# A change to a kernel

A Trainium2 kernel in raw Bass. Each change is traced through the code before it is run; then its result is given, and at the end why.

## The inputs

From the reference program:

~~~python
kernel_name = 'mk_xattn_ffn_d1_seqx_r4_57d4df'
~~~

The reference program's inputs, by name, type and shape:

~~~text
x: float32 [16, 112, 256]
ctx_1024: float32 [16, 375, 256]
mask_BxS2_ik0: int32 [16, 375]
L0_xattn_Wq: float32 [256, 256]
L0_xattn_bq: float32 [256]
L0_xattn_Wk: float32 [256, 256]
L0_xattn_bk: float32 [256]
L0_xattn_Wv: float32 [256, 256]
L0_xattn_bv: float32 [256]
L0_xattn_Wo: float32 [256, 256]
L0_xattn_bo: float32 [256]
L0_ffn_router_w: float32 [256, 8]
L0_ffn_w1: float32 [8, 256, 512]
L0_ffn_w2: float32 [8, 512, 256]
~~~

## The kernel

This version passes the check below. Parts that the changes do not touch are left out, as marked.

~~~python
from contextlib import ExitStack
import concourse.bass as bass
from concourse import mybir
F32 = mybir.dt.float32
F32R = mybir.dt.float32r
I32 = mybir.dt.int32
ALU = mybir.AluOpType
ACT = mybir.ActivationFunctionType
AX = mybir.AxisListType
P = 128
B, S, D = 16, 112, 256
C = 375
CP = C + 1
H, DK = 16, 16
E, F = 8, 512
KD = D // P
KF = F // P
# ... lines 18 to 21 left out
T = B * S
NT = T // P
# ... lines 24 to 26 left out
TG = 2 * P
NTG = T // TG
TOP = 2
STEPS = T * TOP // TG + E - 1
TP = T + TG
NB = 2 * STEPS
HALF_NT = NT // 2
# ... lines 34 to 41 left out
RINGS = 3
VC = 32
MAGIC = 0x5f3759df
# ... lines 45 to 51 stand in the diff
        self.i, self.off = i, off
        self.par, self.turn, self.n = off % 2, i + off // 2, 2 * i + off
        self.ring, self.lap = off % RINGS, off // RINGS
    def after(self, k):
        return Batch(self.i, self.off + k)
def xattn_moe_kernel(nc, x_rows, x_tiles, ctx_t, mask, wq_t, wk_t, wv_t, wo_t, bq, bk, bv, bo,
                     router_w, w1, w2, out):
    ctx = ExitStack()
    with ctx:
        def sem(name):
            return ctx.enter_context(nc.semaphore(name))
        base = (nc.sbuf_base + 63) // 64 * 64
        cursor = {"at": base, "top": base}
        def sb(name, shape, dt=F32):
            size = 4
            for n in shape[1:]:
                size *= n
            off = cursor["at"]
            cursor["at"] += (size + 63) // 64 * 64
# ... lines 71 to 80 stand in the diff
        bo_b = sb("bo_b", [P, D])
        bq_c = sb("bq_c", [P, KD])
        bk_c = sb("bk_c", [P, KD])
        bv_c = sb("bv_c", [P, KD])
        stats = sb("stats", [P, B, 6])
        moments = sb("moments", [P, B, 2])
        std = sb("std", [P, B])
# ... lines 88 to 97 stand in the diff
        shared = cursor["at"]
        xh = [sb(f"x_t_hi{p}", [P, KD, SG], F32R) for p in range(2)]
        xl = [sb(f"x_t_lo{p}", [P, KD, SG], F32R) for p in range(2)]
        q_end = cursor["at"]
        def expert_buffers(p):
            return (sb(f"w1_hi{p}", [P, KD, F], F32R), sb(f"w1_lo{p}", [P, KD, F], F32R),
                    sb(f"w2_hi{p}", [P, KF, D], F32R), sb(f"w2_lo{p}", [P, KF, D], F32R))
# ... lines 105 to 107 left out
        attn_start = cursor["at"]
# ... lines 109 to 137 left out
        queries_end, cursor["at"] = cursor["at"], xr_at
        ks.append(sb(f"k_stack{RINGS - 1}", [P, HALF, CP], F32R))
        qs.append(sb(f"q_stack{RINGS - 1}", [P, HALF, 2 * S], F32R))
        assert cursor["at"] <= xr_at + 4 * (B * D + KD * SG), "the last ring lies where x and the first q_hi were"
        cursor["at"] = queries_end
# ... lines 143 to 161 stand in the diff
        chosen = sb("chosen_experts", [P, TOP, NT, E])
        of_chosen = sb("of_chosen", [P, TOP, NT, E])
        both = sb("both_experts", [P, NT + 1, E], F32R)
        gcol = [sb(f"gate_col{n}", [P, NT]) for n in range(4)]
        place = sb("place", [P, TOP, NT])
        place_i = sb("place_i", [P, TOP, NT], I32)
        block_i = sb("block_of_i", [P, TOP, NT], I32)
# ... lines 169 to 181 stand in the diff
        rph = sb("router_padded_hi", [P, KD, P], F32R)
        rpl = sb("router_padded_lo", [P, KD, P], F32R)
        logits_t = [sb(f"logits_t{p}", [E, TG]) for p in range(2)]
        zeros = sb("zeros", [P, D])
        ones = sb("ones", [P, P], F32R)
        earlier = sb("earlier", [P, P], F32R)
        block_start = sb("block_start", [P, E, T // TG])
        rows_below = sb("rows_below", [P, E, E])
        step_no = sb("step_no", [1, STEPS, E])
        is_block = sb("is_block", [P, E, T // TG])
        blocks = sb("blocks", [P, E])
        blocks_to = sb("blocks_to", [P, E, E])
        block_end = sb("block_end", [P, E])
        first_row = sb("first_row", [P, E])
# ... lines 196 to 210 stand in the diff
        q_stacked = [sem(f"q_stacked{p}") for p in range(RINGS)]
        mx_stacked = [sem(f"mx_stacked{p}") for p in range(RINGS)]
        q_written = [sem(f"q_written{p}") for p in range(2)]
        bias_in, vo_bias_in, xr_first_in, xr_rest_in, x2_in, rw_in = (sem(n) for n in (
            "bias_in", "vo_bias_in", "xr_first_in", "xr_rest_in", "x2_in", "rw_in"))
        zeros_set, const_set, ident_set, filled = (sem(n) for n in (
            "zeros_set", "const_set", "ident_set", "filled"))
        wh_ready, wl_ready, rw_ready = (sem(n) for n in (
            "wh_ready", "wl_ready", "rw_ready"))
        ch_ready, cl_ready = (sem(n) for n in ("ch_ready", "cl_ready"))
        keep_in = [sem(f"keep_in{p}") for p in range(2)]
        mask_in, mask_pad, masked_set, mask_rows_ready, mask_written = (sem(n) for n in (
            "mask_in", "mask_pad", "masked_set", "mask_rows_ready", "mask_written"))
        kproj_done, kf_ready, kh_ready, kl_ready = (sem(n) for n in (
            "kproj_done", "kf_ready", "kh_ready", "kl_ready"))
        vproj_done, vx_ready = (sem(n) for n in (
            "vproj_done", "vx_ready"))
        smax_done, max_read, maxt_done, mx_ready = (sem(n) for n in (
            "smax_done", "max_read", "maxt_done", "mx_ready"))
        st_done, pf_ready, pv_done = (sem(n) for n in (
            "st_done", "pf_ready", "pv_done"))
        ot_ready, ott_done, rsum_ready, an_ready, at_done = (sem(n) for n in (
            "ot_ready", "ott_done", "rsum_ready", "an_ready", "at_done"))
        th_ready, tl_ready = (sem(n) for n in (
            "th_ready", "tl_ready"))
        stats_ready, mom_ready, std_ready, rstd_ready, xn_ready = (sem(n) for n in (
            "stats_ready", "mom_ready", "std_ready", "rstd_ready", "xn_ready"))
        xt_done, xh_ready, xl_ready = (sem(n) for n in (
            "xt_done", "xh_ready", "xl_ready"))
        qproj_done, qf_ready, qh_ready, ql_ready = (sem(n) for n in (
            "qproj_done", "qf_ready", "qh_ready", "ql_ready"))
        xb_ready, oproj_done, resid_added, chain_step, xn2_ready = (sem(n) for n in (
            "xb_ready", "oproj_done", "resid_added", "chain_step", "xn2_ready"))
        ft_done, fh_ready, fl_ready, route_done = (sem(n) for n in (
            "ft_done", "fh_ready", "fl_ready", "route_done"))
        pads_set, padded, lt_ready, logits_done = (sem(n) for n in (
            "pads_set", "padded", "lt_ready", "logits_done"))
        logits_read, shifted_ready, gate_exp = (sem(n) for n in (
            "logits_read", "shifted_ready", "gate_exp"))
        h_done, hf_ready, hh_ready, hl_ready, w1h_ready, w1l_ready, w2h_ready, w2l_ready = (sem(n) for n in (
# ... lines 251 to 268 stand in the diff
        def has(b):
            return not isinstance(b.n, int) or 0 <= b.n < B
        def is_step(t):
            return not isinstance(t.n, int) or 0 <= t.n < STEPS
        @block.sync
        def _(sp):
            def load_ctx(b):
# ... lines 276 to 278 left out
                for k in range(KD):
                    sp.dma_start(c_raw[b.par][:, k, 0:C], ctx_t[k, :, bass.ds(b.n, 1), :]
                                 .rearrange("p a n -> p (a n)")).then_inc(ctx_in[b.par], 16)
            def load_keep(b):
                if not early(b, 2):
                    sp.wait_ge(kf_ready, KD * (b.n - 1))
                sp.dma_start(keep[b.par][:, :], keep_scratch[bass.ds(b.n, 1), :].to_broadcast([P, CP]))\
                    .then_inc(keep_in[b.par], 16)
            def stack_queries(b):
                if not early(b, RINGS):
                    sp.wait_ge(st_done, QUADS * (b.n - RINGS + 1))
                if b.n >= RINGS - 1:
                    sp.wait_ge(filled, N_FILLS)
                for a in range(2):
                    row = PARTS * DK * a
                    sp.dma_start(qs[b.ring][row:row + PARTS * DK, :, S * a:S * (a + 1)].bitcast(F32),
                                 q_scratch[a, :, :, S * b.n:S * (b.n + 1)]
                                 .rearrange("c (d q) n -> (c d) q n", q=HALF)).then_inc(q_stacked[b.ring], 16)
                sp.dma_start(ks[b.ring][R_MASK:ROWS, :, :].bitcast(F32),
                             mask_scratch[b.n:b.n + 1, :, :].rearrange("a p n -> p a n")
                             .to_broadcast([4, HALF, CP])).then_inc(q_stacked[b.ring], 16)
            def stack_keys(b):
                for c, src in enumerate((kh, kh, kl)):
                    if c != 1:
                        sp.wait_ge((kh_ready, kl_ready)[c // 2], b.n + 1)
                    for a in range(2):
                        row = DK * (PARTS * a + c)
                        sp.dma_start(ks[b.ring][row:row + DK, :, :].bitcast(F32), src[:, a, :].bitcast(F32))\
                            .then_inc(k_stacked[b.ring], 16)
            def stack_max(b):
                for r in range(2):
                    sp.wait_ge(mx_ready, 2 * b.n + r + 1)
                    sp.dma_start(qs[b.ring][R_MAX + r:R_MAX + r + 1, :, :].bitcast(F32)
                                 .rearrange("p q (a n) -> p (q a) n", a=2), mx[:, r, :].bitcast(F32))\
                        .then_inc(mx_stacked[b.ring], 16)
            def turn(b):
# ... lines 315 to 322 left out
            first = Batch(0, 0)
            def load_rows(group, done):
                sp.dma_start(xr[:, group, :], x_rows[group].rearrange("b s d -> s b d")).then_inc(done, 16)
# ... lines 326 to 354 left out
            sp.dma_start(bo_b[:, :], bo.to_broadcast([P, D])).then_inc(vo_bias_in, 16)
# ... lines 356 to 371 left out
            stack_max(first)
            for p in range(2):
                sp.wait_ge(q_written[p], 96 * NG // 2)
            for b in range(B):
                turn(Batch(0, b))
# ... lines 377 to 418 stand in the diff
            for p in range(2):
                last = pool.memset(c_raw[p][:, :, C:CP], 0.0)
            last.then_inc(zeros_set, 1)
# ... lines 422 to 424 left out
            pool.affine_select(out=ident[:, :], in_=ident[:, :], compare_op=ALU.not_equal, fill=1.0, base=0,
                               pattern=[[-1, P]], channel_multiplier=1).then_inc(ident_set, 1)
            pool.wait_ge(ident_set, 2)
            def ctx_low(b):
                pool.wait_ge(ch_ready, b.n + 1)
                pool.tensor_tensor(cl[b.par][:, :, :], c_raw[b.par][:, :, :], ch[b.par][:, :, :].bitcast(F32),
                                   ALU.subtract).then_inc(cl_ready, 1)
            def key_low(b):
                pool.wait_ge(kh_ready, b.n + 1)
                if not early(b, 1):
                    before = b.after(-1)
                    pool.wait_ge(k_stacked[before.ring], 96 * (before.lap + 1))
                pool.tensor_tensor(kl[:, :, :], kf[:, :, :], kh[:, :, :].bitcast(F32), ALU.subtract)\
                    .then_inc(kl_ready, 1)
            def mask_rows():
                pool.wait_ge(mask_in, 16)
                pool.wait_ge(mask_pad, 1)
                pool.tensor_scalar(masked[:, :], m_all[:, :], 0.0, None, ALU.is_equal).then_inc(masked_set, 1)
# ... lines 443 to 463 left out
            first = Batch(0, 0)
# ... lines 465 to 477 left out
            ctx_low(first.after(2))
            query_low(3)
            for p in range(2):
                pool.wait_ge(q_written[p], 96 * NG // 2)
            fill(range(6, N_FILLS))
            pool.iota(numbers_i[:, 0:P], pattern=[[1, P]], base=0, channel_multiplier=0)
# ... lines 484 to 489 stand in the diff
            pool.tensor_copy(numbers[:, :], numbers_i[:, :]).then_inc(numbers_set, 1)
            def turn(b):
                if has(b.after(2)):
# ... lines 493 to 495 left out
            for b in range(B + 1):
                turn(Batch(0, b))
            pool.wait_ge(tl_ready, KD * B)
# ... lines 499 to 502 left out
            pool.memset(zeros[:, :], 0.0).then_inc(tri_set, 1)
            pool.wait_ge(tri_set, 1)
            pool.affine_select(out=earlier[:, :], in_=ones[:, :].bitcast(F32), compare_op=ALU.is_gt, fill=0.0, base=0,
                               pattern=[[1, P]], channel_multiplier=-1).then_inc(tri_set, 1)
            pool.wait_ge(x2_in, 16)
            pool.wait_ge(vo_bias_in, 16)
            for g in range(NTG):
                pair = slice(2 * g, 2 * g + 2)
# ... lines 511 to 518 stand in the diff
                    pool.wait_ge(list_ready, 1)
# ... lines 520 to 542 stand in the diff
                act.wait_ge(aw_in[n], 16)
                act.copy(wh[:, n, :, :], wraw[n]).then_inc(wh_ready, 1)
            def ctx_high(b):
                act.wait_ge(ctx_in[b.par], 32 * (b.turn + 1))
                if early(b, 2):
# ... lines 548 to 550 left out
                act.copy(ch[b.par][:, :, :], c_raw[b.par][:, :, :]).then_inc(ch_ready, 1)
            def key_high(b):
                act.wait_ge(kf_ready, 2 * (b.n + 1))
                if not early(b, 1):
                    before = b.after(-1)
                    act.wait_ge(k_stacked[before.ring], 96 * (before.lap + 1))
                act.copy(kh[:, :, :], kf[:, :, :]).then_inc(kh_ready, 1)
# ... lines 558 to 579 left out
            def out_copy(b):
# ... lines 581 to 583 left out
                act.copy(ot[:, :], ps[:, BK_OUT, 0:QUADS * S]).then_inc(ot_ready, 1)
# ... lines 585 to 591 left out
            def x_high(g):
# ... lines 593 to 595 left out
                act.copy(xh[g % 2][:, :, :], ps[:, 0:2, 0:SG]).then_inc(xh_ready, 1)
            def q_high(g):
# ... lines 598 to 600 left out
                act.copy(qh[g % 2][:, :, :], qf[:, :, :]).then_inc(qh_ready, 1)
            first = Batch(0, 0)
# ... lines 603 to 629 left out
            act.copy(rwh[:, :, :], rw_raw[:, :, :]).then_inc(rw_ready, 1)
            def turn(b):
# ... lines 632 to 648 left out
                if has(before):
                    attn_high(before)
                if has(b):
# ... lines 652 to 657 stand in the diff
                    act.wait_ge(route_done, g - 1)
                act.copy(fh[g % 2][:, :, :], ps[:, BK_T + g % 2, :].rearrange("p (k n) -> p k n", k=KD))\
                    .then_inc(fh_ready, 1)
            def rows_high(t):
                act.wait_ge(rt_done, t.n + 1)
                if not early(t, 2):
                    act.wait_ge(h_done, t.n - 1)
# ... lines 665 to 674 stand in the diff
                    act.wait_ge(hl_ready, t.n - 1)
                    act.wait_ge(y_done, t.n - 1)
                src = ps[:, 2 * t.par:2 * t.par + 2, :].rearrange("p a (b n) -> p (a b) n", b=2)
# ... lines 678 to 687 stand in the diff
                    rows_high(t.after(1))
# ... lines 689 to 694 stand in the diff
                    act.wait_ge(logits_done, g - 1)
                act.copy(logits_t[g % 2][:, :], ps[0:E, BK_LT, 0:TG]).then_inc(lt_ready, 1)
            for g in range(NTG):
                flat_high(g)
                if g >= 1:
                    copy_logits_t(g - 1)
# ... lines 701 to 708 stand in the diff
                dve.wait_ge(wh_ready, n + 1)
                dve.tensor_tensor(wl[:, n, :, :], wraw[n], wh[:, n, :, :].bitcast(F32), ALU.subtract)\
                    .then_inc(wl_ready, 1)
            def keys(b, t):
                if t == 0:
                    dve.wait_ge(keep_in[b.par], 16 * (b.turn + 1))
                    if not early(b, 1):
                        dve.wait_ge(kl_ready, b.n)
                dve.wait_ge(kproj_done, 2 * b.n + t + 1)
                dve.scalar_tensor_tensor(out=kf[:, t, :], in0=ps[:, BK_KV + t, 0:CP], scalar=bk_c[:, t:t + 1],
                                         in1=keep[b.par][:, :], op0=ALU.add, op1=ALU.mult).then_inc(kf_ready, 1)
            def attn_low(b):
                dve.wait_ge(th_ready, KD * (b.n + 1))
                for k in range(KD):
                    col = slice(S * b.n, S * (b.n + 1))
                    dve.scalar_tensor_tensor(out=tl[:, k, col], in0=ps[:, BK_AT, S * k:S * (k + 1)],
                                             scalar=bv_c[:, k:k + 1], in1=th[:, k, col].bitcast(F32),
                                             op0=ALU.add, op1=ALU.subtract).then_inc(tl_ready, 1)
# ... lines 727 to 733 left out
            def max_rows(b):
                dve.wait_ge(maxt_done, b.n + 1)
                if not early(b, 1):
                    before = b.after(-1)
                    dve.wait_ge(mx_stacked[before.ring], 32 * (before.lap + 1))
# ... lines 739 to 742 left out
            def normalise(b):
# ... lines 744 to 750 left out
                dve.tensor_tensor(ah[:, :].rearrange("p (a q d) -> p q a d", a=2, q=HALF), o[:, :, :, 0:DK],
                                  rsum[:, :].rearrange("p (q a b) -> p q a b", a=2, b=1)
                                  .to_broadcast([S, HALF, 2, DK]), ALU.mult).then_inc(an_ready, 1)
            first = Batch(0, 0)
# ... lines 755 to 765 left out
            def normalise_x(g):
# ... lines 767 to 770 left out
                for b in range(GB * g, GB * (g + 1)):
                    dve.tensor_scalar(xr[:, b, :], xr[:, b, :], moments[0:S, b, 0:1], rstd[0:S, b:b + 1],
                                      ALU.subtract, ALU.mult).then_inc(xn_ready, 1)
            def x_low(g):
                dve.wait_ge(xh_ready, g + 1)
                dve.tensor_tensor(xl[g % 2][:, :, :], ps[:, 0:2, 0:SG], xh[g % 2][:, :, :].bitcast(F32),
                                  ALU.subtract).then_inc(xl_ready, 1)
            def queries(g):
                for t in range(KD):
# ... lines 780 to 782 left out
                    dve.tensor_scalar(qf[:, t, :], ps[:, (2, BK_OUT)[t], 0:SG], bq_c[:, t:t + 1], DK ** -0.5,
                                      ALU.add, ALU.mult).then_inc(qf_ready, 1)
# ... lines 785 to 818 left out
            def turn(b):
# ... lines 820 to 835 left out
            def step(ins):
                n_steps[0] += 1
                ins.then_inc(chain_step, 1)
                dve.wait_ge(chain_step, n_steps[0])
            def residual(g):
                dve.wait_ge(oproj_done, g + 1)
                dve.wait_ge(xb_ready, g + 1)
                dve.tensor_tensor(x2[:, 2 * g:2 * g + 2, :], ps[:, g, :].rearrange("p (n d) -> p n d", n=2),
                                  x2[:, 2 * g:2 * g + 2, :], ALU.add).then_inc(resid_added, 1)
                if g >= 1:
                    row_stats(g - 1)
            def row_stats(g):
                dve.wait_ge(resid_added, g + 1)
# ... lines 849 to 873 left out
            def flat_low(g):
                dve.wait_ge(fh_ready, g + 1)
                dve.tensor_tensor(fl[g % 2][:, :, :], ps[:, BK_T + g % 2, :].rearrange("p (k n) -> p k n", k=KD),
                                  fh[g % 2][:, :, :].bitcast(F32), ALU.subtract).then_inc(fl_ready, 1)
# ... lines 878 to 887 left out
            def find_first():
                dve.wait_ge(logits_done, NTG)
# ... lines 890 to 926 left out
            def by_block(src):
                return src[:, :, :].rearrange("p c (n a) -> p c n a", a=1).to_broadcast([P, TOP, NT, NB])
            def token_blocks():
                dve.wait_ge(numbers_set, 2)
                step(dve.tensor_tensor(is_its_block[:, :, :, :], by_block(block_of),
                                       block_no.rearrange("p (c n a) -> p c n a", c=1, n=1)
                                       .to_broadcast([P, TOP, NT, NB]), ALU.is_equal))
                dve.tensor_tensor(block_token[:, :, :, :], is_its_block[:, :, :, :],
                                  token_no.rearrange("p (c n a) -> p c n a", c=1, a=1)
                                  .to_broadcast([P, TOP, NT, NB]), ALU.mult).then_inc(token_blocks_ready, 1)
            def places_in_block(c, half):
                tiles = slice(HALF_NT * half, HALF_NT * (half + 1))
                dve.tensor_tensor(is_place[:, c, tiles, :],
# ... lines 940 to 960 stand in the diff
                step(dve.tensor_tensor(passed[:, :, :], block_end[0:1, :].rearrange("p (a e) -> p a e", a=1)
                                       .to_broadcast([1, STEPS, E]), step_no[:, :, :], ALU.is_le))
                step(dve.tensor_reduce(step_expert[:, :], passed[:, :, :], AX.X, ALU.add))
                step(dve.tensor_scalar(step_expert[:, :], step_expert[:, :], float(E - 1), None, ALU.min))
                dve.tensor_copy(expert_of[:, :], step_expert[:, :]).then_inc(table_ready, 1)
            def weigh():
                dve.wait_ge(gate_exp, 1)
                step(dve.tensor_reduce(c0[:, :], expd[:, :, :], AX.X, ALU.add))
                step(dve.reciprocal(c1[:, :], c0[:, :]))
                step(dve.tensor_tensor(t0[:, :, :], expd[:, :, :], wide2(c1), ALU.mult))
                step(dve.tensor_tensor(t1[:, :, :], t0[:, :, :], both[:, 0:NT, :].bitcast(F32), ALU.mult))
                step(dve.tensor_reduce(c2[:, :], t1[:, :, :], AX.X, ALU.add))
                step(dve.tensor_scalar(c3[:, :], c2[:, :], GATE_EPS, None, ALU.max))
                step(dve.reciprocal(c0[:, :], c3[:, :]))
# ... lines 975 to 1013 stand in the diff
                if e:
                    dve.memset(rows_below[:, e, 0:e], float(TG))
                dve.memset(rows_below[:, e, e:E], 0.0)
            for n in range(STEPS):
                last = dve.memset(step_no[:, n, :], float(n))
# ... lines 1019 to 1029 left out
            for g in range(NTG):
                flat_low(g)
                if g + 2 < NTG:
# ... lines 1033 to 1051 stand in the diff
                for n, (lhs, rhs) in enumerate(terms):
                    last = pe.matmul(o, lhs, rhs, start=n == 0, stop=n == len(terms) - 1)
                return last
# ... lines 1055 to 1083 left out
            def head_scores(b, turns):
                for s in turns:
                    if s == 0:
                        pe.wait_ge(q_stacked[b.ring], 48 * (b.lap + 1))
                        pe.wait_ge(k_stacked[b.ring], 96 * (b.lap + 1))
# ... lines 1089 to 1092 left out
                    elif s == 1 and not early(b, 3):
                        pe.wait_ge(tl_ready, KD * (b.n - 2))
                    a, q = s % 2, s // 2
                    pe.matmul(ps[0:S, BK_MAX + a, 0:CP], qs[b.ring][0:R_MAX, q, S * a:S * (a + 1)],
                              ks[b.ring][0:R_MAX, q, :], start=True, stop=True).then_inc(smax_done, 1)
# ... lines 1098 to 1100 left out
            def quad_scores(b, j):
                if j == 0:
                    pe.wait_ge(mx_stacked[b.ring], 32 * (b.lap + 1))
# ... lines 1104 to 1132 left out
            def attn_transpose(b):
                pe.wait_ge(an_ready, b.n + 1)
                if not has(b.after(2)):
                    pe.wait_ge(tl_ready, KD * b.n)
# ... lines 1137 to 1139 left out
            def turn(b):
# ... lines 1141 to 1147 left out
                def outputs(of, j):
# ... lines 1149 to 1185 left out
            first = Batch(0, 0)
# ... lines 1187 to 1262 left out
            def rank():
# ... lines 1264 to 1268 left out
                for n in range(NT):
                    last = pe.matmul(ps[:, BK_RANK, (n + 1) * E:wide].rearrange("p (n e) -> p n e", e=E), ones[:, :],
                                     both[:, n:n + 1, :].to_broadcast([P, NT - n, E]), start=False, stop=n == NT - 1)
# ... lines 1272 to 1290 stand in the diff
                    pe.wait_ge(rl_ready, t.n - 1)
                for k in range(KD):
                    for a in range(2):
                        last = pe.transpose(ps[:, BK_T + t.par, TG * k + P * a:TG * k + P * (a + 1)],
                                            rows[t.ring][:, a, k * P:(k + 1) * P], ident[:, :])
                last.then_inc(rt_done, 1)
            def hidden(t):
                pe.wait_ge(rl_ready, t.n + 1)
                pe.wait_ge(w1l_ready, t.n + 1)
                if not early(t, 2):
                    pe.wait_ge(hh_ready, t.n - 1)
                for f in range(KF):
                    c = slice(f * P, (f + 1) * P)
                    last = product(ps[:, 2 * t.par + f // 2, TG * (f % 2):TG * (f % 2 + 1)],
                                   [(w[t.par][:, k, c], x[t.par][:, k, :]) for k in range(KD)
                                    for w, x in ((w1h, fh), (w1l, fh), (w1h, fl))])
                last.then_inc(h_done, 1)
            def expert_out(t):
# ... lines 1309 to 1315 stand in the diff
                                   [(x[t.par][:, f, m], w[t.par][:, f, :]) for f in range(KF)
                                    for x, w in ((hh, w2h), (hh, w2l), (hl, w2h))])
                last.then_inc(y_done, 1)
            def step(t):
                if is_step(t):
                    hidden(t)
                if is_step(t.after(1)):
                    rows_transpose(t.after(1))
                if is_step(t.after(-1)):
                    expert_out(t.after(-1))
            pe.wait_ge(wl_ready, 4)
            pe.wait_ge(th_ready, KD * B)
            pe.wait_ge(tl_ready, KD * B)
# ... lines 1329 to 1381 left out
~~~

## The check

Each version is built for the chip and then run in the instruction-level simulator with its race detector on. The run must end, and the outputs must be finite and agree with the reference within bounds. A version can fail by a data race, a semaphore race, a deadlock, NaN or inf, wrong values, a read of memory that it has not written, or a refusal by the build. The simulator fills memory that was never written with NaN and refuses most reads of bytes that still belong to an earlier tile.

## Change 1, to the kernel above

~~~diff
--- before.py
+++ after.py
@@ -45,7 +45,8 @@
 BK_ST, BK_MAX, BK_KV, BK_OUT = 0, 3, 5, 7
 BK_AT = BK_MAX + 1
 BK_T, BK_LT, BK_L, BK_RANK, BK_Y = 6, 5, 4, 6, 4
-BK_TOKEN, BK_WEIGHT = 7, 5
+BK_TOKEN = 7
+SPARE_SLOTS = T * TOP
 N_FILLS = 8
 class Batch:
     def __init__(self, i, off):
@@ -71,10 +72,14 @@
             cursor["top"] = max(cursor["top"], cursor["at"])
             return nc.alloc_sbuf_tensor_at(name, shape, dt, offset=off)
         ident = sb("ident", [P, P])
+        hidden_at = cursor["at"]
         th = sb("attn_t_hi", [P, KD, T], F32R)
         tl = sb("attn_t_lo", [P, KD, T], F32R)
+        hidden_end = cursor["at"]
+        expert_odd_at = cursor["at"]
         wh = sb("attn_w_hi", [P, 4, KD, D], F32R)
         wl = sb("attn_w_lo", [P, 4, KD, D], F32R)
+        expert_odd_end = cursor["at"]
         rw_raw = sb("router_raw", [P, KD, E])
         rwh = sb("router_hi", [P, KD, E], F32R)
         rwl = sb("router_lo", [P, KD, E], F32R)
@@ -88,10 +93,12 @@
         rstd = sb("rstd", [P, B])
         pos = sb("gate_pos", [P, NT, E])
         eps_c = sb("eps_c", [P, 1])
-        numbers_i = sb("numbers_i", [P, P + 2 * NB + NT], I32)
-        numbers = sb("numbers", [P, P + 2 * NB + NT])
+        numbers_i = sb("numbers_i", [P, P + 3 * NB + NT], I32)
+        numbers = sb("numbers", [P, P + 3 * NB + NT])
         place_no, block_no = numbers[:, 0:P], numbers[:, P:P + NB]
         token_no, spare_no = numbers[:, P + NB:P + NB + NT], numbers[:, P + NB + NT:P + 2 * NB + NT]
+        spare_slot_no = numbers[:, P + 2 * NB + NT:P + 3 * NB + NT]
+        rows_at = cursor["at"]
         w_raw0 = sb("w1_raw0", [P, KD, F]), sb("w2_raw0", [P, KF, D])
         wraw = [w_raw0[0][:, 0:2, 0:256], w_raw0[0][:, 0:2, 256:512],
                 w_raw0[1][:, 0:2, :], w_raw0[1][:, 2:4, :]]
@@ -143,19 +150,27 @@
         cursor["at"] = attn_start
         x2 = sb("x2", [P, NT, D])
         assert cursor["at"] <= attn_start + 6 * KD * CP * 4, "x2 lies where the context's parts were"
-        hidden_at = cursor["at"]
+        w1_all = sb("w1_all", [P, E, KD * F])
+        w2_all = sb("w2_all", [P, E, KF * D])
+        weights_end, cursor["at"] = cursor["at"], rows_at
+        rows = [sb(f"rows{p}", [P, 2, D]) for p in range(RINGS)]
+        assert cursor["at"] <= shared, "the gathered rows lie where the first raw weights were"
+        cursor["at"] = hidden_at
         hf = [sb(f"h_f32{p}", [P, KF, TG]) for p in range(2)]
         hh = [sb(f"h_hi{p}", [P, KF, TG], F32R) for p in range(2)]
         hl = [sb(f"h_lo{p}", [P, KF, TG], F32R) for p in range(2)]
-        hidden_end, cursor["at"] = cursor["at"], hidden_at
+        assert cursor["at"] <= hidden_end, "the hidden rows lie where the transposed attention was"
+        cursor["at"] = hidden_at
         is_place = sb("is_place", [P, TOP, NT, P], F32R)
         is_its_block = sb("is_its_block", [P, TOP, NT, NB])
         block_token = sb("block_token", [P, TOP, NT, NB], F32R)
         assert cursor["at"] <= hidden_end, "the lists are made where the hidden rows come"
-        cursor["at"] = hidden_end
+        cursor["at"] = attn_start + 4 * NT * D
+        y_back = [sb(f"y_back{c}", [P, NT, D]) for c in range(TOP)]
+        assert cursor["at"] <= weights_end, "the outputs come back where the experts' raw weights were"
+        cursor["at"] = weights_end
         fh = [sb(f"flat_t_hi{p}", [P, KD, TG], F32R) for p in range(2)]
         fl = [sb(f"flat_t_lo{p}", [P, KD, TG], F32R) for p in range(2)]
-        rows = [sb(f"rows{p}", [P, 2, D]) for p in range(RINGS)]
         yo = [sb(f"y_out{p}", [P, 2, D]) for p in range(2)]
         xn2 = sb("xn2", [P, NT, D])
         gates = [sb(f"gate{n}", [P, NT, E]) for n in range(7)]
@@ -169,13 +184,14 @@
         block_of = sb("block_of", [P, TOP, NT])
         in_block = sb("in_block", [P, TOP, NT])
         weight = sb("weight", [P, TOP, NT])
-        weight_hi = sb("weight_hi", [P, TOP, NT], F32R)
-        weight_lo = sb("weight_lo", [P, TOP, NT], F32R)
-        block_weight = sb("block_weight", [P, TOP, NT, 2, NB], F32R)
+        first_listed = sb("first_listed", [P, NB])
+        listed = sb("listed", [P, NB])
         spare = sb("spare", [P, NB])
         token_i = sb("token_of_row", [P, NB], I32)
-        row_weight = sb("weight_of_row", [P, NB])
-        row_weight_lo = sb("weight_lo_of_row", [P, NB])
+        second_base = sb("second_base", [P, NB])
+        slot_base = sb("slot_base", [P, NB])
+        spare_slot = sb("spare_slot", [P, NB])
+        slot_i = sb("slot_of_row", [P, NB], I32)
         nw = [sb(f"newton{n}", [P, NT]) for n in range(4)]
         st2 = sb("stats2", [P, NT, 6])
         mo2 = sb("moments2", [P, NT, 2])
@@ -196,15 +212,16 @@
         passed = sb("passed", [1, STEPS, E])
         step_expert = sb("step_expert", [1, STEPS])
         expert_of = sb("expert_of_step", [1, STEPS], I32)
-        w_raw = w_raw0, (sb("w1_raw1", [P, KD, F]), sb("w2_raw1", [P, KF, D]))
+        cursor["at"] = expert_odd_at
         w1h, w1l, w2h, w2l = zip(expert_even, expert_buffers(1))
+        assert cursor["at"] <= expert_odd_end, "the odd steps' weights lie where the attention's were"
         assert cursor["top"] <= nc.sbuf_usable_end, (cursor, nc.sbuf_usable_end)
         ps = ctx.enter_context(nc.psum_tensor("ps", [P, 8, 512], F32))
         mask_scratch = nc.dram_tensor("mask_scratch", [B, 4, CP], F32).ap()
         keep_scratch = nc.dram_tensor("keep_scratch", [B, CP], F32).ap()
         q_scratch = nc.dram_tensor("q_scratch", [KD, PARTS, P, T], F32).ap()
         xn_rows = nc.dram_tensor("xn_rows", [TP, D], F32).ap()
-        total = nc.dram_tensor("total", [TP, D], F32).ap()
+        y_rows = nc.dram_tensor("y_rows", [TOP * T + NB * P, D], F32).ap()
         aw_in = [sem(f"aw_in{n}") for n in range(4)]
         ctx_in = [sem(f"ctx_in{p}") for p in range(2)]
         k_stacked = [sem(f"k_stacked{p}") for p in range(RINGS)]
@@ -251,18 +268,19 @@
             "h_done", "hf_ready", "hh_ready", "hl_ready", "w1h_ready", "w1l_ready", "w2h_ready", "w2l_ready"))
         consts_set, tri_set, both_ready, ranked, table_ready = (sem(n) for n in (
             "consts_set", "tri_set", "both_ready", "ranked", "table_ready"))
-        numbers_set, xn_written, total_written = (sem(n) for n in (
-            "numbers_set", "xn_written", "total_written"))
-        token_blocks_ready, weight_blocks_ready, places_ready = (sem(n) for n in (
-            "token_blocks_ready", "weight_blocks_ready", "places_ready"))
-        tokens_listed, weights_listed, list_ready = (sem(n) for n in (
-            "tokens_listed", "weights_listed", "list_ready"))
+        numbers_set, xn_written = (sem(n) for n in (
+            "numbers_set", "xn_written"))
+        token_blocks_ready, places_ready = (sem(n) for n in (
+            "token_blocks_ready", "places_ready"))
+        tokens_listed, list_ready, slots_ready = (sem(n) for n in (
+            "tokens_listed", "list_ready", "slots_ready"))
         rt_done, rh_ready, rl_ready = (sem(n) for n in ("rt_done", "rh_ready", "rl_ready"))
-        y_done, y_copied, y_added, out_written = (sem(n) for n in (
-            "y_done", "y_copied", "y_added", "out_written"))
+        y_done, y_copied, first_added, out_ready, out_written = (sem(n) for n in (
+            "y_done", "y_copied", "first_added", "out_ready", "out_written"))
+        y_scattered = [sem(f"y_scattered{p}") for p in range(2)]
+        y_in = [sem(f"y_in{g}") for g in range(NTG)]
         rows_in = [sem(f"rows_in{p}") for p in range(RINGS)]
-        w1_in = [sem(f"w1_in{p}") for p in range(2)]
-        w2_in = [sem(f"w2_in{p}") for p in range(2)]
+        w1_in, w2_in = (sem(n) for n in ("w1_in", "w2_in"))
         block = ctx.enter_context(nc.Block())
         def early(b, n):
             return isinstance(b.n, int) and b.n < n
@@ -377,42 +395,20 @@
             sp.wait_ge(vproj_done, 2 * B)
             sp.dma_start(x2[:, :, :], x_tiles.rearrange("n p d -> p n d")).then_inc(x2_in, 16)
             sp.wait_ge(tri_set, 1)
-            for rows_of, done in ((xn_rows, xn_written), (total, total_written)):
-                sp.dma_start(rows_of[T:TP, :].rearrange("(p n) d -> p n d", n=2),
-                             zeros[:, :].rearrange("p (a d) -> p a d", a=1).to_broadcast([P, 2, D])).then_inc(done, 16)
-            def token_rows(rows_of, g):
-                return rows_of[g * TG:(g + 1) * TG, :].rearrange("(n p) d -> p n d", p=P)
-            for g in range(NTG):
-                sp.wait_ge(resid_added, g + 1)
-                sp.dma_start(token_rows(total, g), x2[:, 2 * g:2 * g + 2, :]).then_inc(total_written, 16)
+            sp.dma_start(xn_rows[T:TP, :].rearrange("(p n) d -> p n d", n=2),
+                         zeros[:, :].rearrange("p (a d) -> p a d", a=1).to_broadcast([P, 2, D])).then_inc(xn_written, 16)
             for g in range(NTG):
                 sp.wait_ge(xn2_ready, g + 1)
-                sp.dma_start(token_rows(xn_rows, g), xn2[:, 2 * g:2 * g + 2, :]).then_inc(xn_written, 16)
-            sp.wait_ge(table_ready, 1)
-            def load_w(t, part, w, low_ready, arrived):
-                e = sp.value_load(expert_of[0:1, t.n:t.n + 1], min_val=0, max_val=E - 1)
-                if not early(t, 2):
-                    sp.wait_ge(low_ready, t.n - 1)
-                sp.dma_start(w_raw[t.par][part][:, :, :], w[bass.ds(e, 1), :, :, :].rearrange("a k p n -> p (a k) n"))\
-                    .then_inc(arrived[t.par], 16)
-            def load_w1(t):
-                load_w(t, 0, w1, w1l_ready, w1_in)
-            def load_w2(t):
-                load_w(t, 1, w2, w2l_ready, w2_in)
-            def step(t):
-                if is_step(t.after(2)):
-                    load_w1(t.after(2))
-                if is_step(t.after(1)):
-                    load_w2(t.after(1))
-            zeroth = Batch(0, 0)
-            load_w1(zeroth)
-            load_w2(zeroth)
-            load_w1(zeroth.after(1))
-            for n in range(STEPS - 1):
-                step(Batch(0, n))
-            sp.wait_ge(y_added, 16 * 2 * STEPS)
-            sp.dma_start(out, total[0:T, :].rearrange("(n p) d -> n p d", p=P)).then_inc(out_written, 16)
-            sp.wait_ge(out_written, 16)
+                sp.dma_start(xn_rows[g * TG:(g + 1) * TG, :].rearrange("(n p) d -> p n d", p=P),
+                             xn2[:, 2 * g:2 * g + 2, :]).then_inc(xn_written, 16)
+            for p in range(2):
+                sp.wait_ge(y_scattered[p], 32 * ((STEPS - p + 1) // 2))
+            for g in range(NTG):
+                for c in range(TOP):
+                    sp.dma_start(y_back[c][:, 2 * g:2 * g + 2, :],
+                                 y_rows[c * T + g * TG:c * T + (g + 1) * TG, :].rearrange("(n p) d -> p n d", p=P))\
+                        .then_inc(y_in[g], 16)
+            sp.wait_ge(out_written, 16 * NTG)
         @block.gpsimd
         def _(pool):
             pool.memset(m_all[:, C:CP], 0).then_inc(mask_pad, 1)
@@ -484,6 +480,8 @@
             pool.iota(numbers_i[:, P:P + NB], pattern=[[1, NB]], base=0, channel_multiplier=0)
             pool.iota(numbers_i[:, P + NB:P + NB + NT], pattern=[[P, NT]], base=1, channel_multiplier=1)
             pool.iota(numbers_i[:, P + NB + NT:P + 2 * NB + NT], pattern=[[0, STEPS], [P, 2]], base=T + 1,
+                      channel_multiplier=1)
+            pool.iota(numbers_i[:, P + 2 * NB + NT:P + 3 * NB + NT], pattern=[[P, NB]], base=SPARE_SLOTS + 1,
                       channel_multiplier=1)\
                 .then_inc(numbers_set, 1)
             pool.wait_ge(numbers_set, 1)
@@ -511,8 +509,8 @@
                 pool.tensor_tensor(x2[:, pair, :], x2[:, pair, :],
                                    bo_b[:, :].rearrange("p (a n) -> p a n", a=1).to_broadcast([P, 2, D]),
                                    ALU.add).then_inc(xb_ready, 1)
-            def token_of(t, a):
-                return bass.IndirectOffsetOnAxis(ap=token_i[:, 2 * t.n + a:2 * t.n + a + 1], axis=0)
+            def row_of(index, t, a):
+                return bass.IndirectOffsetOnAxis(ap=index[:, 2 * t.n + a:2 * t.n + a + 1], axis=0)
             def gather_rows(t):
                 if early(t, 1):
                     pool.wait_ge(xn_written, 16 * (NTG + 1))
@@ -520,23 +518,21 @@
                 if not early(t, RINGS):
                     pool.wait_ge(rt_done, t.n - RINGS + 1)
                 for a in range(2):
-                    pool.indirect_dma_start(rows[t.ring][:, a, :], None, xn_rows, token_of(t, a))\
+                    pool.indirect_dma_start(rows[t.ring][:, a, :], None, xn_rows, row_of(token_i, t, a))\
                         .then_inc(rows_in[t.ring], 16)
-            def add_rows(t):
-                pool.wait_ge(y_copied, 2 * (t.n + 1))
+            def scatter_outputs(t):
                 if early(t, 1):
-                    pool.wait_ge(total_written, 16 * (NTG + 1))
-                else:
-                    pool.wait_ge(y_added, 16 * 2 * t.n)
+                    pool.wait_ge(slots_ready, 1)
+                pool.wait_ge(y_copied, t.n + 1)
                 for a in range(2):
-                    pool.indirect_dma_start(total, token_of(t, a), yo[t.par][:, a, :], None, compute_op=ALU.add)\
-                        .then_inc(y_added, 16)
+                    pool.indirect_dma_start(y_rows, row_of(slot_i, t, a), yo[t.par][:, a, :], None)\
+                        .then_inc(y_scattered[t.par], 16)
             for n in range(-RINGS, STEPS + 1):
                 t = Batch(0, n)
                 if is_step(t.after(RINGS)):
                     gather_rows(t.after(RINGS))
                 if is_step(t.after(-1)):
-                    add_rows(t.after(-1))
+                    scatter_outputs(t.after(-1))
         @block.scalar
         def _(act):
             def attn_weight(n):
@@ -652,6 +648,11 @@
                     exps(b, 3)
             for b in range(B + 1):
                 turn(Batch(0, b))
+            act.wait_ge(tl_ready, KD * B)
+            for w, w_all, arrived in ((w1, w1_all, w1_in), (w2, w2_all, w2_in)):
+                for e in range(E):
+                    act.dma_start(w_all[:, e, :].rearrange("p (k n) -> p k n", k=w.shape[1]),
+                                  w[e].rearrange("k p n -> p k n")).then_inc(arrived, 16)
             def flat_high(g):
                 act.wait_ge(ft_done, g + 1)
                 if g >= 2:
@@ -665,10 +666,12 @@
                 act.copy(fh[t.par][:, :, :], ps[:, BK_T + t.par, :].rearrange("p (k n) -> p k n", k=KD))\
                     .then_inc(rh_ready, 1)
             def w1_high(t):
-                act.wait_ge(w1_in[t.par], 16 * (t.turn + 1))
+                if early(t, 1):
+                    act.wait_ge(w1_in, 16 * E)
                 if not early(t, 2):
                     act.wait_ge(h_done, t.n - 1)
-                act.copy(w1h[t.par][:, :, :], w_raw[t.par][0][:, :, :]).then_inc(w1h_ready, 1)
+                act.copy(w1h[t.par][:, :, :], w1_all[:, bass.ds(experts[t.n], 1), :]
+                         .rearrange("p a (k n) -> p (a k) n", k=KD)).then_inc(w1h_ready, 1)
             def silu(t):
                 act.wait_ge(h_done, t.n + 1)
                 if not early(t, 2):
@@ -678,10 +681,18 @@
                 act.activation(hf[t.par][:, :, :], src, ACT.Silu).then_inc(hf_ready, 1)
                 act.activation(hh[t.par][:, :, :], src, ACT.Silu).then_inc(hh_ready, 1)
             def w2_high(t):
-                act.wait_ge(w2_in[t.par], 16 * (t.turn + 1))
+                if early(t, 1):
+                    act.wait_ge(w2_in, 16 * E)
                 if not early(t, 2):
                     act.wait_ge(y_done, t.n - 1)
-                act.copy(w2h[t.par][:, :, :], w_raw[t.par][1][:, :, :]).then_inc(w2h_ready, 1)
+                act.copy(w2h[t.par][:, :, :], w2_all[:, bass.ds(experts[t.n], 1), :]
+                         .rearrange("p a (k n) -> p (a k) n", k=KF)).then_inc(w2h_ready, 1)
+            def copy_y(t):
+                act.wait_ge(y_done, t.n + 1)
+                if not early(t, 2):
+                    act.wait_ge(y_scattered[t.par], 32 * t.turn)
+                act.copy(yo[t.par][:, :, :], ps[:, BK_Y + t.par, :].rearrange("p (a n) -> p a n", a=2))\
+                    .then_inc(y_copied, 1)
             def step(t):
                 if is_step(t.after(1)):
                     w1_high(t.after(1))
@@ -689,6 +700,8 @@
                 if is_step(t):
                     silu(t)
                     w2_high(t)
+                if is_step(t.after(-1)):
+                    copy_y(t.after(-1))
             def copy_logits_t(g):
                 act.wait_ge(route_done, g + 1)
                 if g >= 2:
@@ -701,8 +714,14 @@
             copy_logits_t(NTG - 1)
             act.wait_ge(shifted_ready, 1)
             act.activation(gates[2][:, :, :], gates[1][:, :, :], ACT.Exp).then_inc(gate_exp, 1)
-            for n in range(-1, STEPS):
+            act.wait_ge(table_ready, 1)
+            experts = [act.value_load(expert_of[0:1, n:n + 1], min_val=0, max_val=E - 1) for n in range(STEPS)]
+            for n in range(-1, STEPS + 1):
                 step(Batch(0, n))
+            for g in range(NTG):
+                act.wait_ge(out_ready, 2 * (g + 1))
+                act.dma_start(out[2 * g:2 * g + 2, :, :].rearrange("n p d -> p n d"), x2[:, 2 * g:2 * g + 2, :])\
+                    .then_inc(out_written, 16)
         @block.vector
         def _(dve):
             def attn_weight_low(n):
@@ -940,21 +959,21 @@
                                   in_block[:, c, tiles].rearrange("p (n a) -> p n a", a=1).to_broadcast([P, HALF_NT, P]),
                                   place_no.rearrange("p (n a) -> p n a", n=1).to_broadcast([P, HALF_NT, P]),
                                   ALU.is_equal).then_inc(places_ready, 1)
-            def weight_blocks(part):
-                dve.tensor_tensor(block_weight[:, :, :, part, :], is_its_block[:, :, :, :],
-                                  by_block((weight_hi, weight_lo)[part]).bitcast(F32), ALU.mult)\
-                    .then_inc(weight_blocks_ready, 1)
             def list_tokens():
                 dve.wait_ge(tokens_listed, 1)
-                listed = ps[:, BK_TOKEN, 0:NB]
-                step(dve.scalar_tensor_tensor(out=spare[:, :], in0=listed, scalar=0.0, in1=spare_no,
+                step(dve.tensor_copy(first_listed[:, :], ps[:, BK_TOKEN, 0:NB]))
+                step(dve.tensor_tensor(listed[:, :], ps[:, BK_TOKEN, NB:2 * NB], first_listed[:, :], ALU.add))
+                step(dve.scalar_tensor_tensor(out=spare[:, :], in0=listed[:, :], scalar=0.0, in1=spare_no,
                                               op0=ALU.is_equal, op1=ALU.mult))
-                dve.scalar_tensor_tensor(out=token_i[:, :], in0=listed, scalar=-1.0, in1=spare[:, :],
+                dve.scalar_tensor_tensor(out=token_i[:, :], in0=listed[:, :], scalar=-1.0, in1=spare[:, :],
                                          op0=ALU.add, op1=ALU.add).then_inc(list_ready, 1)
-            def list_weights():
-                dve.wait_ge(weights_listed, 1)
-                step(dve.tensor_copy(row_weight_lo[:, :], ps[:, BK_WEIGHT, NB:2 * NB]))
-                step(dve.tensor_tensor(row_weight[:, :], ps[:, BK_WEIGHT, 0:NB], row_weight_lo[:, :], ALU.add))
+            def list_slots():
+                dve.tensor_scalar(second_base[:, :], ps[:, BK_TOKEN, NB:2 * NB], 0.0, float(T), ALU.is_gt, ALU.mult)
+                step(dve.scalar_tensor_tensor(out=spare_slot[:, :], in0=listed[:, :], scalar=0.0, in1=spare_slot_no,
+                                              op0=ALU.is_equal, op1=ALU.mult))
+                step(dve.tensor_tensor(slot_base[:, :], second_base[:, :], listed[:, :], ALU.add))
+                dve.scalar_tensor_tensor(out=slot_i[:, :], in0=slot_base[:, :], scalar=-1.0, in1=spare_slot[:, :],
+                                         op0=ALU.add, op1=ALU.add).then_inc(slots_ready, 1)
             def plan_steps():
                 step(dve.scalar_tensor_tensor(out=block_end[:, :], in0=first_row[:, :], scalar=1.0 / TG, in1=blocks[:, :],
                                               op0=ALU.mult, op1=ALU.add))
@@ -975,39 +994,32 @@
                 step(dve.tensor_tensor(cw[:, :, :], t1[:, :, :], wide2(c0), ALU.mult))
                 step(dve.tensor_tensor(of_chosen[:, :, :, :], each_choice(cw), chosen[:, :, :, :], ALU.mult))
                 step(dve.tensor_reduce(weight[:, :, :], of_chosen[:, :, :, :], AX.X, ALU.add))
-                step(dve.tensor_copy(weight_hi[:, :, :], weight[:, :, :]))
-                step(dve.tensor_tensor(weight_lo[:, :, :], weight[:, :, :], weight_hi[:, :, :].bitcast(F32), ALU.subtract))
             def rows_low(t):
                 dve.wait_ge(rh_ready, t.n + 1)
                 dve.tensor_tensor(fl[t.par][:, :, :], ps[:, BK_T + t.par, :].rearrange("p (k n) -> p k n", k=KD),
                                   fh[t.par][:, :, :].bitcast(F32), ALU.subtract).then_inc(rl_ready, 1)
-            def split_low(t, raw, high, low, ready, done):
-                dve.wait_ge(ready, t.n + 1)
-                dve.tensor_tensor(low[t.par][:, :, :], raw[:, :, :], high[t.par][:, :, :].bitcast(F32),
-                                  ALU.subtract).then_inc(done, 1)
+            def w1_low(t):
+                dve.wait_ge(w1h_ready, t.n + 1)
+                dve.tensor_tensor(w1l[t.par][:, :, :], w1_all[:, bass.ds(experts[t.n], 1), :]
+                                  .rearrange("p a (k n) -> p (a k) n", k=KD), w1h[t.par][:, :, :].bitcast(F32),
+                                  ALU.subtract).then_inc(w1l_ready, 1)
+            def w2_low(t):
+                dve.wait_ge(w2h_ready, t.n + 1)
+                dve.tensor_tensor(w2l[t.par][:, :, :], w2_all[:, bass.ds(experts[t.n], 1), :]
+                                  .rearrange("p a (k n) -> p (a k) n", k=KF), w2h[t.par][:, :, :].bitcast(F32),
+                                  ALU.subtract).then_inc(w2l_ready, 1)
             def h_low(t):
                 dve.wait_ge(hh_ready, t.n + 1)
                 dve.tensor_tensor(hl[t.par][:, :, :], hf[t.par][:, :, :], hh[t.par][:, :, :].bitcast(F32),
                                   ALU.subtract).then_inc(hl_ready, 1)
-            def weigh_y(t):
-                if early(t, 1):
-                    list_weights()
-                dve.wait_ge(y_done, t.n + 1)
-                if not early(t, 2):
-                    dve.wait_ge(y_added, 16 * 2 * (t.n - 1))
-                for a in range(2):
-                    dve.tensor_scalar(yo[t.par][:, a, :], ps[:, BK_Y + t.par, D * a:D * (a + 1)],
-                                      row_weight[:, 2 * t.n + a:2 * t.n + a + 1], None, ALU.mult).then_inc(y_copied, 1)
             def expert_step(t):
                 after = t.after(1)
                 if is_step(after):
-                    split_low(after, w_raw[after.par][0], w1h, w1l, w1h_ready, w1l_ready)
+                    w1_low(after)
                     rows_low(after)
-                if is_step(t.after(-1)):
-                    weigh_y(t.after(-1))
                 if is_step(t):
                     h_low(t)
-                    split_low(t, w_raw[t.par][1], w2h, w2l, w2h_ready, w2l_ready)
+                    w2_low(t)
             for b in range(T // TG):
                 dve.memset(block_start[:, :, b:b + 1], float(TG * b))
             for e in range(E):
@@ -1033,19 +1045,29 @@
                     normalise_rows(g + 2)
             find_first()
             find_second()
-            weigh()
             place_rows()
             token_blocks()
             places_in_block(0, 0)
             places_in_block(0, 1)
             plan_steps()
+            dve.wait_ge(table_ready, 1)
+            experts = [dve.value_load(expert_of[0:1, n:n + 1], min_val=0, max_val=E - 1) for n in range(STEPS)]
             places_in_block(1, 0)
             places_in_block(1, 1)
-            weight_blocks(0)
             list_tokens()
-            weight_blocks(1)
+            list_slots()
+            weigh()
             for n in range(-1, STEPS + 1):
                 expert_step(Batch(0, n))
+            for g in range(NTG):
+                dve.wait_ge(y_in[g], 16 * TOP)
+                for c in range(TOP):
+                    if c:
+                        dve.wait_ge(first_added, 2 * (g + 1))
+                    for n in (2 * g, 2 * g + 1):
+                        dve.scalar_tensor_tensor(out=x2[:, n, :], in0=y_back[c][:, n, :], scalar=weight[:, c, n:n + 1],
+                                                 in1=x2[:, n, :], op0=ALU.mult, op1=ALU.add)\
+                            .then_inc((first_added, out_ready)[c], 1)
         @block.tensor
         def _(pe):
             def product(o, terms):
@@ -1272,19 +1294,13 @@
                 last.then_inc(ranked, 1)
             def list_rows():
                 pe.wait_ge(token_blocks_ready, 1)
-                tiles = [(c, n) for c in range(TOP) for n in range(NT)]
-                for c, n in tiles:
-                    if n % HALF_NT == 0:
-                        pe.wait_ge(places_ready, TOP * c + n // HALF_NT + 1)
-                    last = pe.matmul(ps[:, BK_TOKEN, 0:NB], is_place[:, c, n, :], block_token[:, c, n, :],
-                                     start=(c, n) == tiles[0], stop=(c, n) == tiles[-1])
+                for c in range(TOP):
+                    for n in range(NT):
+                        if n % HALF_NT == 0:
+                            pe.wait_ge(places_ready, TOP * c + n // HALF_NT + 1)
+                        last = pe.matmul(ps[:, BK_TOKEN, NB * c:NB * (c + 1)], is_place[:, c, n, :],
+                                         block_token[:, c, n, :], start=n == 0, stop=n == NT - 1)
                 last.then_inc(tokens_listed, 1)
-                pe.wait_ge(weight_blocks_ready, 2)
-                for c, n in tiles:
-                    last = pe.matmul(ps[:, BK_WEIGHT, 0:2 * NB], is_place[:, c, n, :],
-                                     block_weight[:, c, n, :, :].rearrange("p a b -> p (a b)"),
-                                     start=(c, n) == tiles[0], stop=(c, n) == tiles[-1])
-                last.then_inc(weights_listed, 1)
             def rows_transpose(t):
                 pe.wait_ge(rows_in[t.ring], 32 * (t.lap + 1))
                 if not early(t, 2):
@@ -1309,7 +1325,7 @@
                 pe.wait_ge(hl_ready, t.n + 1)
                 pe.wait_ge(w2l_ready, t.n + 1)
                 if not early(t, 2):
-                    pe.wait_ge(y_copied, 2 * (t.n - 1))
+                    pe.wait_ge(y_copied, t.n - 1)
                 for a in range(2):
                     m = slice(a * P, (a + 1) * P)
                     last = product(ps[:, BK_Y + t.par, D * a:D * (a + 1)],
~~~

### Trace

1. The diff, hunk by hunk.
   - Constants: BK_WEIGHT goes and SPARE_SLOTS = T*TOP comes.
   - Layout: `hidden_at` moves to th/tl, the odd expert buffers to wh/wl, and `rows` to the raw weights. `numbers` gains NB columns. `w1_all`/`w2_all` follow x2, and `y_back` lies over them.
   - Small tiles: weight_hi/lo and block_weight go; listed, slot_base, spare_slot, slot_i and others come.
   - DRAM `y_rows` replaces `total`. Semaphores y_scattered, y_in, first_added, out_ready and slots_ready are new.
   - SP: no `total`, no weight loads; it reads y_rows back.
   - Pool: one more iota; plain scatter replaces accumulate.
   - ACT: loads all weights, value_loads, copy_y, stores out.
   - DVE: list_slots, weigh moved, dynamic slices, final weighted adds.
   - PE: two groups in BK_TOKEN; y_copied counts once per step.

2. Sizes. T=1792, NT=14, NTG=7, STEPS=21, NB=42.
   - th+tl is 28672 B. hf/hh/hl take 6*4096=24576. The lists take 14336+4736+4736=23808. Both fit.
   - wh+wl is 16384, and four odd buffers of 4096 are exactly 16384.
   - rows takes 3*2048=6144 of 8192. y_back takes 28672 of 65536.
   - Second phase: about 58.5 KB to `shared`, 16.4 KB of even buffers, 79872 for x2 and raw weights, 26.6 KB for fh/fl/yo/xn2, and the small tiles. That is near 195 KB against the roughly 208 KiB the Trainium skill's SBUF page leaves. The attention phase grows only by the wider `numbers`, a few hundred bytes.

3. Are attention buffers still in use when ACT loads w1_all? ACT does `act.wait_ge(tl_ready, KD * B)`, 32. The last tl comes after th_ready, which comes after PE's last transpose, which comes after all scores and stacked DMAs. Pool and PE use the same gate. The small tiles that moved address are written behind it or in DVE order after it.

4. Overlays.
   - is_place over th: DVE writes it after the logits, hence after the output projection.
   - hf over is_place: silu(0) needs h_done 1, and hidden(0) needs rows gathered through list_ready, after the list matmuls.
   - w1h[1] over wh: ACT is past table_ready.
   - rows over the raw attention weights: gather waits `xn_written` 16*8=128, from one zero DMA plus seven. The count matches.

5. Weight arrival. Eight DMAs feed w1_in, and w1_high(0) waits 16*8=128, the full total; w2_in is alike. DVE reads w1_all after w1h_ready, which comes after that wait. Dropping `low_ready` is harmless because the raw weights are no longer overwritten until y_back.
   w1l[par] reuse: w1h_ready t+1 follows h_done t-1. w2l[par] follows y_done t-1.

6. PSUM bank 7. Each group for c starts at n==0, so c=1's start clears c=0's bits. The Trainium skill's PSUM page says only bits are cleared and the data stays; group 0 is already finished. `hidden` also puts two closed groups in one bank. Columns 0:42 and 42:84 are disjoint.

7. Can rows_transpose(1), in bank BK_T+1=7, meet list_slots' read of bank 7? list_ready fires before list_slots, so rows_in[1] does not order it. But in PE `step(0)` hidden(0) comes first and waits rl_ready 1, from rows_low(0), which DVE issues after list_slots and weigh. The skill calls VectorE a strict FIFO. rows_transpose(0) uses bank 6. PE order closes this one.

8. Slot arithmetic. token_no is token+1. A first choice gives token; a second gives 1792+token. An empty row gives 3584+p+128*b, maximum 3584+5375=8959, and y_rows has 8960 rows. All indices are unique, so the DMA page's warning about repeated scatter indices is met. Every row 0..3583 is written, since each token has one place per choice.
   Dependencies: first_listed and listed are stepped. second_base precedes the stepped spare_slot on the same queue, and slot_base follows that wait. Each DVE instruction has at most one PSUM input.

9. Scatters. Step t+1's scatter no longer waits for step t's. Would that be a race in y_rows? The rows are disjoint and the write is plain. The old code already left its a=0 and a=1 scatters unordered. A detector taking the whole tensor would have refused those.
   yo reuse: copy_y(2) waits y_scattered[0] at 32, exactly step 0's two DMAs; copy_y(20) waits 320. Final SP waits are 32*11=352 and 32*10=320, matching 11 even and 10 odd steps.

10. Deadlock in the pipeline. ACT step t: w1_high(t+1), rows_high(t+1), silu(t), w2_high(t), copy_y(t-1). The last needs y_done t, in PE step t after hidden(t) and rows_transpose(t+1), with w2l_ready t from DVE expert_step(t-1). expert_out(t) waits y_copied t-1, which is copy_y(t-2). Pool at n=1 gathers 4 on rt_done 2, then scatters 0 on y_copied 1. At the end ACT n=21 does copy_y(20). weigh waits gate_exp, issued before ACT's table_ready wait. No cycle.

11. Moved weigh. It reads expd, both, cw and chosen. place_rows now runs before it and before the gate_exp wait; whether place_rows reuses a gate tile stands in left-out lines. `pos` is a separate tile. This stays open.

12. Registers. ACT and DVE each hold 21 loaded values. The old SP body made 42 value_loads unrolled. The skill does not give a register limit. Closures see `experts` before the step loops run, and both engines wait table_ready first.

13. Finish. y_back over w1_all: the last scatter follows copy_y(20), after all w1 reads. DVE waits y_in[g] 32, the two DMAs. Its c=1 add waits first_added 2(g+1), closing the read after write on x2. out_ready reaches 2(g+1) before ACT's store; SP waits 112. The result x2 + w0*y0 + w1*y1 equals the old sum, provided x2 stays the residual; the old unguarded DMA from x2 supports that. Semaphores grow by about six.

14. Weighing. Every printed new access is closed. The riskiest is list_slots' read of bank 7 against rows_transpose(1), closed by hidden(0)'s `pe.wait_ge(rl_ready, t.n + 1)`. The unseen place_rows tiles and the held registers leave some doubt. The forecast is a pass.

Verdict before the run: it passes the check (chance of passing: 80 in 100).

### Result

The version passed the check. It also gave the right result on a Trainium2 chip.

## Why change 1 passed

A near version failed with a semaphore race:

~~~text
SemaphoreRace: Activation (I-1926) waits for semaphore $212 y_scattered >= 32, which can be met by Pool (I-834) (incremented it to 16), Pool (I-837) (incremented it to 32) and also by Pool (I-848) (incremented it to 48), Pool (I-851) (incremented it to 64): on hardware the wait may pass after either.
~~~

From that version to this one:

~~~diff
--- before.py
+++ after.py
@@ -276,6 +276,7 @@
             "tokens_listed", "list_ready", "slots_ready"))
         rt_done, rh_ready, rl_ready = (sem(n) for n in ("rt_done", "rh_ready", "rl_ready"))
-        y_done, y_copied, y_scattered, first_added, out_ready, out_written = (sem(n) for n in (
-            "y_done", "y_copied", "y_scattered", "first_added", "out_ready", "out_written"))
+        y_done, y_copied, first_added, out_ready, out_written = (sem(n) for n in (
+            "y_done", "y_copied", "first_added", "out_ready", "out_written"))
+        y_scattered = [sem(f"y_scattered{p}") for p in range(2)]
         y_in = [sem(f"y_in{g}") for g in range(NTG)]
         rows_in = [sem(f"rows_in{p}") for p in range(RINGS)]
@@ -401,5 +402,6 @@
                 sp.dma_start(xn_rows[g * TG:(g + 1) * TG, :].rearrange("(n p) d -> p n d", p=P),
                              xn2[:, 2 * g:2 * g + 2, :]).then_inc(xn_written, 16)
-            sp.wait_ge(y_scattered, 16 * 2 * STEPS)
+            for p in range(2):
+                sp.wait_ge(y_scattered[p], 32 * ((STEPS - p + 1) // 2))
             for g in range(NTG):
                 for c in range(TOP):
@@ -525,5 +527,5 @@
                 for a in range(2):
                     pool.indirect_dma_start(y_rows, row_of(slot_i, t, a), yo[t.par][:, a, :], None)\
-                        .then_inc(y_scattered, 16)
+                        .then_inc(y_scattered[t.par], 16)
             for n in range(-RINGS, STEPS + 1):
                 t = Batch(0, n)
@@ -689,5 +691,5 @@
                 act.wait_ge(y_done, t.n + 1)
                 if not early(t, 2):
-                    act.wait_ge(y_scattered, 16 * 2 * (t.n - 1))
+                    act.wait_ge(y_scattered[t.par], 32 * t.turn)
                 act.copy(yo[t.par][:, :, :], ps[:, BK_Y + t.par, :].rearrange("p (a n) -> p a n", a=2))\
                     .then_inc(y_copied, 1)
~~~

The tightest spot is reuse of the two `yo` buffers. Pool now scatters step t+1 without waiting for step t, since `add_rows` and its `pool.wait_ge(y_added, 16 * 2 * t.n)` are gone. Before `copy_y(2)` rewrites `yo[0]`, step 0's two scatters must have landed, while step 1's may be in flight.

The near version used one counter with `act.wait_ge(y_scattered, 16 * 2 * (t.n - 1))`, which is 32 at t = 2. The message names exactly this: I-834 and I-837 raise it to 16 and 32, I-848 and I-851 to 48 and 64. These are likely steps 0 and 1. The Trainium skill's DMA page gives the rule: engines finish independently, so increments of a later DMA can fill an earlier one's count.

Here the increment goes to `y_scattered[t.par]` and the wait is `32 * t.turn`. For t = 2 that is 32 on counter 0. The next increments of counter 0 come from step 2's scatter, which waits `y_copied` 3, issued by `copy_y(2)` after this very wait. So only step 0's two DMAs can meet it; for t = 20 only the ten even steps 0 to 18 can meet 320. SP's last waits, 352 and 320, are full totals.

The trace in hindsight. The forecast was right. Step 9 decided it: its counts, 32, 320, 352 and 320, recount correctly, and "exactly step 0's two DMAs" is true. It never said why step 1's in-flight scatters cannot fill the count, and step 14 ranked the bank 7 read as riskiest instead. The pass settles, for the check, step 11's doubt about `place_rows` and step 12's about the held registers; the correct chip run supports both there. Step 11 rested on left-out lines. Step 9's remark on a detector "taking the whole tensor" was a guess, and step 2's total near 195 KB was partly an estimate.

To carry over. When a change lets DMAs of successive steps overlap while a double buffer waits for an earlier one, check that each wait's counter cannot be raised by the other buffer's DMA in flight, and that the next increment on it is ordered after the wait or after the increments that the wait counts.
